# A change to a kernel

A Trainium2 kernel in raw Bass. Each change is traced through the code before it is run; then its result is given, and at the end why.

## The inputs

From the reference program:

~~~python
kernel_name = 'mk_gnn_preln_d1_gnn_r64_0b2905'
_drawn_inputs = setup_inputs
def setup_inputs(seed: int=0):
    np.random.seed(seed)
    _w = jnp.asarray
    def _rec_inputs():
        import jax
        import jax.numpy as jnp
        _gk = jax.random.key(seed)
        x = -0.000202 + 1 * jax.random.normal(jax.random.fold_in(_gk, 1), (100000, 64), jnp.float32)
        src = jax.random.randint(jax.random.fold_in(_gk, 2), (50000,), 0, 100000, jnp.int32)
        dst = jax.random.randint(jax.random.fold_in(_gk, 3), (50000,), 0, 100000, jnp.int32)
        _o = jnp.argsort(dst, stable=True)
        src = src[_o]
        dst = dst[_o]
        edge_attr_16 = 0.000196303 + 1.00016 * jax.random.normal(jax.random.fold_in(_gk, 11), (50000, 16), jnp.float32)
        return (x, src, dst, edge_attr_16)
    x, src, dst, edge_attr_16 = _rec_inputs()
    def _L0_gnn_setup():
        import jax, jax.numpy as jnp
        import numpy as np
        N, E = (100000, 25000)
        IN_DIM, OUT_DIM, EDGE_DIM, H = (64, 64, 16, 4)
        HD = OUT_DIM // H
        NEG_SLOPE = 0.2
        EPS_SOFTMAX = 1e-08
        EPS_LN = 1e-05
        key = jax.random.key(seed)
        ks = jax.random.split(key, 8)
        return {'x': jax.random.normal(ks[0], (N, IN_DIM), jnp.float32), 'edge_index': jax.random.randint(ks[1], (2, E), 0, N, jnp.int64 if jax.config.jax_enable_x64 else jnp.int32), 'edge_attr': jax.random.normal(ks[2], (E, EDGE_DIM), jnp.float32), 'W_node': jax.random.normal(ks[3], (IN_DIM, OUT_DIM), jnp.float32) / np.sqrt(IN_DIM), 'W_edge': jax.random.normal(ks[4], (EDGE_DIM, H), jnp.float32) / np.sqrt(EDGE_DIM), 'attn_src': jax.random.normal(ks[5], (H, HD), jnp.float32), 'attn_dst': jax.random.normal(ks[6], (H, HD), jnp.float32), 'ln_gamma': jnp.ones((OUT_DIM,), jnp.float32), 'ln_beta': jnp.zeros((OUT_DIM,), jnp.float32)}
    _L0_gnn_all = _L0_gnn_setup()
    _L0_gnn_in = {k: v for k, v in _L0_gnn_all.items() if k in ('W_node', 'W_edge', 'attn_src', 'attn_dst', 'ln_gamma', 'ln_beta')}
    del _L0_gnn_all
    return {'x': x, 'src': src, 'dst': dst, 'edge_attr_16': edge_attr_16, 'L0_gnn_W_node': _L0_gnn_in['W_node'], 'L0_gnn_W_edge': _L0_gnn_in['W_edge'], 'L0_gnn_attn_src': _L0_gnn_in['attn_src'], 'L0_gnn_attn_dst': _L0_gnn_in['attn_dst'], 'L0_gnn_ln_gamma': _L0_gnn_in['ln_gamma'], 'L0_gnn_ln_beta': _L0_gnn_in['ln_beta']}
def setup_inputs(seed=0):
    import zlib
    import numpy as np
    out = dict(_drawn_inputs(seed))
    spreads = {'L0_gnn_ln_gamma': (1.0, 0.2), 'L0_gnn_ln_beta': (0.0, 0.1)}
    factors = {'L0_gnn_attn_dst': 13.022, 'edge_attr_16': 2.869, 'L0_gnn_W_edge': 2.807}
    for name, (base, spread) in spreads.items():
        noise = np.random.default_rng([zlib.crc32(name.encode()), seed]).standard_normal(out[name].shape)
        drawn = base * np.exp(spread * noise) if base else spread * noise
        out[name] = jnp.asarray(drawn.astype(out[name].dtype))
    for name, factor in factors.items():
        out[name] = (out[name] * factor).astype(out[name].dtype)
    return out
~~~

## The kernel

This version passes the check below. Parts that the changes do not touch are left out, as marked.

~~~python
# ... lines 1 to 7 stand in the diff
    def enter(self, step, first, per_step):
        self.before, self.per_step = self.base + self.n, per_step
        self.base, self.n = per_step * step + (self.before - per_step * first), 0
    def leave(self, turns):
        assert self.n == self.per_step, (self.n, self.per_step)
        self.base, self.n = self.before + self.per_step * turns, 0
    def link(self, instruction):
        instruction.then_inc(self.sem, 1)
        self.n += 1
        self.engine.wait_ge(self.sem, self.base + self.n)
def wait(engine, sem, value):
    if not (isinstance(value, int) and value <= 0):
        engine.wait_ge(sem, value)
class Unit:
    def __init__(self, u, kind, idx, turn, slot, ring, half=0):
        self.u, self.kind, self.idx, self.turn = u, kind, idx, turn
        self.slot, self.ring, self.half = slot, ring, half
def gnn_layer_kernel(nc, x, src, dst, edge_attr, w_node, w_edge, attn_src, attn_dst, gamma, beta, out):
    f32, i32 = mybir.dt.float32, mybir.dt.int32
    ALU, ACT, AX = mybir.AluOpType, mybir.ActivationFunctionType, mybir.AxisListType
    P = 128
    N, F = x.shape
    E, ED = edge_attr.shape
    H = w_edge.shape[1]
    HD = F // H
    EPS_LN, EPS_SOFTMAX, NEG_SLOPE = 1e-5, 1e-8, 0.2
    U = 14
    EDGES = -(-E // (P * U)) * U
    CHUNKS = EDGES // U
    LAST_E = E - (P - 1) * EDGES
    ROWS = N // P // 2 * 2
    DC = 2 * U
    REST = ROWS - (CHUNKS - 1) * DC
    TAIL = N - P * ROWS
# ... lines 42 to 47 stand in the diff
    G = F + H
    BANK = 512
    UH = U // 2
    SQUARES = BANK + UH * G
    assert U * F <= SQUARES and SQUARES + U <= 2 * BANK and UH * G <= BANK and UH % 2 == 1
    ctx = ExitStack()
    with ctx:
        def sb(name, shape, dt=f32):
            return ctx.enter_context(nc.sbuf_tensor(name, shape, dt))
        def sem(name):
# ... lines 58 to 71 stand in the diff
        fix_f = sb("fix_f", [P, 4])
        ident = sb("ident", [P, P])
        center = sb("center", [P, P])
# ... lines 75 to 77 left out
        w_pair_edge = sb("w_pair_edge", [P, 2, 2, G])
        first_h = sb("first_h", [P, F])
        first_x = sb("first_x", [P, F])
        fix_row = sb("fix_row", [P, F])
        fix_tmp = sb("fix_tmp", [P, F])
        fix_stat = sb("fix_stat", [P, 8])
        ones_pair = sb("ones_pair", [P, 2])
# ... lines 85 to 93 stand in the diff
        xT = sb("xT", [P, 2, U * F])
        squares = sb("squares", [P, 2, U * F])
        relu = sb("relu", [P, 2, U * F])
        attn_b = relu[:, 0, 0:2 * F].rearrange("p (n f) -> p n f", n=2)
        attn_w = relu[:, 1, 0:2 * F].rearrange("p (n f) -> p n f", n=2)
        work = sb("work", [P, 2, U * F])
        var = sb("var", [P, 2, U])
        part = sb("part", [P, 2, U])
# ... lines 102 to 108 stand in the diff
        peak = sb("peak", [P, H, U + 1])
        args = sb("args", [P, 2, H, U])
        exps = sb("exps", [P, 2, H, U])
        decay4 = sb("decay4", [P, H, U + 1])
        inv = sb("inv", [P, H, U])
        mean = sb("mean", [P, U])
        peak_t = sb("peak_t", [P, H, U])
        head_add = sb("head_add", [P, G + H])
        head_sum = sb("head_sum", [P, G])
        head_peak = sb("head_peak", [P, H])
        R = G * (U + 1)
        decay = nodes[:, 0:R].rearrange("p (g k) -> p g k", g=G)
        terms = nodes[:, R:2 * R].rearrange("p (g k) -> p g k", g=G)
        sums = nodes[:, 2 * R:3 * R].rearrange("p (g k) -> p g k", g=G)
        psT = ctx.enter_context(nc.psum_tensor("psT", [P, 1024], f32))
        psC = ctx.enter_context(nc.psum_tensor("psC", [P, 1024], f32))
        psH = [ctx.enter_context(nc.psum_tensor(f"psH{r}", [P, 1024], f32)) for r in range(2)]
# ... lines 126 to 136 stand in the diff
        pool_const = sem("pool_const")
        const_ready = sem("const_ready")
        flags_ready = sem("flags_ready")
        turned = sem("turned")
        turned_copied = sem("turned_copied")
# ... lines 142 to 157 left out
        final_done = sem("final_done")
# ... lines 159 to 172 left out
        PER_GATHER = 16 * U
        def unit1(s, i):
            if isinstance(s, int) and 6 * s + i >= UNITS:
                return unit2(0, 6 * s + i - UNITS)
            it, k = divmod(i, 3)
# ... lines 178 to 186 stand in the diff
        out_tail = out[P * ROWS:N, :].rearrange("(p j) f -> p (j f)", j=2)
        ends = relu[:, :, :].rearrange("p r c -> p (r c)")[:, 0:5 * G].rearrange("p (n g) -> p n g", n=5)
# ... lines 189 to 210 stand in the diff
            sp.dma_start(w_two[F:P, :], w_node).then_inc(weights_in, 16)
            for n, a in enumerate((attn_src, attn_dst)):
                sp.dma_start(attn_b[:, n, :], a.rearrange("h d -> (h d)").partition_broadcast(P)).then_inc(weights_in, 16)
            sp.dma_start(gamma_b[:, :], gamma.partition_broadcast(P)).then_inc(weights_in, 16)
# ... lines 215 to 233 stand in the diff
                    if t + 2 < CHUNKS - 1:
                        load_nodes(unit1(0, 3 * (t + 2) + i))
                    elif t + 2 == CHUNKS - 1:
                        base, at = DC * F, (CHUNKS - 1) * DC * F
                        if i == 1:
                            sp.dma_start(nodes[:, base:base + U * F], x_main[:, at:at + U * F]).then_inc(nodes_in[1][0], 16)
                            continue
# ... lines 241 to 246 stand in the diff
            sp.dma_start(out_main[:, at + U * F:ROWS * F],
                         done_rows[:, 1, 0:left, :].rearrange("p j f -> p (j f)")).then_inc(rows_stored[1], 16)
            sp.dma_start(out_tail, done_rows[0:PT, 1, left:left + 2, :].rearrange("p j f -> p (j f)"))\
                .then_inc(rows_stored[1], 16)
            for half in range(2):
# ... lines 252 to 350 stand in the diff
                last.then_inc(turned, 1)
            def take_mean(u):
                pe.wait_ge(turned_copied, u.u + 1)
                pe.wait_ge(relu_ready, u.u)
                for a in range(0, U * F, 512):
                    b = min(a + 512, U * F)
                    last = nc.tensor.matmul(psC[:, a:b], center[:, :], xT[:, u.ring, a:b], start=True, stop=True)
                last.then_inc(centered, 1)
            def project(u):
                pe.wait_ge(relu_ready, u.u + 1)
                pe.wait_ge(h_free, u.u + 1)
                ps = psH[u.ring]
                def edge_rows(m, first, end):
                    at = 2 * m + first
                    col = at * G if at < UH else BANK + (at - UH) * G
                    w = w_pair_edge[:, int(u.kind == "dst"), first:end].rearrange("p r g -> p (r g)")
                    nc.tensor.matmul(ps[:, col:col + (end - first) * G], relu[:, u.ring, m * P:(m + 1) * P], w,
                                     start=True, stop=True)
                for m in range(U // 2):
                    if u.kind == "node":
                        nc.tensor.matmul(ps[:, m * P:(m + 1) * P], relu[:, u.ring, m * P:(m + 1) * P],
                                         w_pair_centered[:, :], start=True, stop=True)
                    elif 2 * m + 1 == UH:
                        edge_rows(m, 0, 1)
                        edge_rows(m, 1, 2)
                    else:
                        edge_rows(m, 0, 2)
                    last = nc.tensor.matmul(ps[:, SQUARES + 2 * m:SQUARES + 2 * (m + 1)],
                                            squares[:, u.ring, m * P:(m + 1) * P], ones_pair[:, :],
                                            start=True, stop=True)
# ... lines 381 to 406 stand in the diff
            last.then_inc(ends_turned, 1)
            pe.wait_ge(totals_ready, 1)
            nc.tensor.transpose(psC[:, 0:G], totals[:, :], ident[0:G, 0:G]).then_inc(totals_turned, 1)
        @block.scalar
        def _(act):
            def copy_turned(u):
                act.wait_ge(turned, u.u + 1)
                nc.scalar.copy(xT[:, u.ring, :], psT[:, 0:U * F]).then_inc(turned_copied, 1)
            def square_and_relu(u):
                act.wait_ge(centered, u.u + 1)
                nc.scalar.square(squares[:, u.ring, :], psC[:, 0:U * F])
                nc.scalar.activation(relu[:, u.ring, :], psC[:, 0:U * F], ACT.Relu).then_inc(relu_ready, 1)
            def square_h(u):
                act.wait_ge(h_ready, u.u + 1)
                if u.kind == "node":
                    nc.scalar.square(work[:, u.ring, :], psH[u.ring][:, 0:U * F]).then_inc(h_squared, 1)
            def root(u):
                act.wait_ge(var_ready, u.u + 1)
                nc.scalar.sqrt(std[:, u.ring, :], var[:, u.ring, :]).then_inc(std_ready, 1)
# ... lines 426 to 447 left out
            def chunk(u, ahead):
                root(u)
                act.wait_ge(args_ready, u.idx + 1)
                nc.scalar.activation(exps[:, :, :, :], args[:, :, :, :], ACT.Exp).then_inc(exps_ready, 1)
                act.wait_ge(decay_ready, u.idx + 1)
# ... lines 453 to 455 left out
                nc.scalar.copy(decay[:, F:G, :], decay4[:, :, :]).then_inc(decay_long, 1)
# ... lines 457 to 459 left out
                act.wait_ge(y_centered, u.idx + 1)
                nc.scalar.square(work[:, 1, :], done_rows[:, u.slot].rearrange("p j f -> p (j f)")).then_inc(y_squared, 1)
                act.wait_ge(var2_ready, u.idx + 1)
# ... lines 463 to 465 left out
            with act.Fori(0, STEPS - 1) as s:
                for j in range(2):
                    chunk(unit2(s, j), unit2(s, j + 1))
            chunk(unit2(STEPS - 1, 0), unit2(STEPS - 1, 1))
            chunk(unit2(STEPS - 1, 1), None)
            act.wait_ge(ends_turned, 1)
            nc.scalar.copy(ends_t[:, 0:4, :].rearrange("p n q -> p (n q)"), psT[0:G, 0:512])
            nc.scalar.copy(ends_t[:, 4, :], psT[0:G, 512:512 + P]).then_inc(ends_turned, 1)
# ... lines 474 to 479 left out
        @block.vector
        def _(dve):
# ... lines 482 to 490 stand in the diff
            link(V.memset(ones_pair[:, :], 0.0))
            for r in range(2):
# ... lines 493 to 496 left out
            V.tensor_tensor(center[:, :], center[:, :], ident[:, :], ALU.add)
            dve.wait_ge(weights_in, 7 * 16)
            link(V.tensor_reduce(w_row[:, 0:1], w_two[:, :], AX.X, ALU.add))
            V.tensor_scalar(w_row[:, 1:2], w_row[:, 0:1], 1.0 / F, None, ALU.mult)
            for n in range(2):
                V.tensor_tensor(attn_w[:, n, :], w_two[:, :], attn_b[:, n, :], ALU.mult)
            link(V.memset(w_row[:, 2:3], 0.0))
            for r in range(2):
# ... lines 505 to 507 left out
                for n in range(2):
                    V.tensor_copy(w_pair_edge[lo:lo + F, n, r, 0:F], w_two[lo:lo + F, :])
                    last = V.tensor_reduce(w_pair_edge[lo:lo + F, n, r, F:G],
                                           attn_w[lo:lo + F, n, :].rearrange("p (h d) -> p h d", h=H), AX.X, ALU.add)
            last.then_inc(const_ready, 1)
# ... lines 513 to 517 left out
            dve.wait_ge(dst_in, 5 * 16)
            link(V.tensor_copy(dst_f[:, :], dst_int[:, :]))
            link(V.memset(dst_f[0:1, 0:1], -1.0))
# ... lines 521 to 527 stand in the diff
            V.tensor_tensor(head_end[:, :], head[:, 0:EDGES], head[:, 1:EDGES + 1], ALU.subtract)
            link(V.tensor_tensor(flag, flag, head[:, 0:EDGES], ALU.is_gt))
            link(V.scalar_tensor_tensor(flag, here, NONE, flag, ALU.subtract, ALU.mult))
            V.tensor_scalar(scatter_idx[:, :], flag, NONE, None, ALU.add)
            link(V.tensor_tensor(fix_f[:, 0:1], here[:, EDGES - 1:EDGES], nxt[:, EDGES - 1:EDGES], ALU.is_equal))
            link(V.tensor_tensor(fix_f[:, 1:2], fix_f[:, 0:1], head[:, EDGES - 1:EDGES], ALU.mult))
            link(V.tensor_tensor(fix_f[:, 2:3], head[:, 0:1], fix_f[:, 1:2], ALU.is_gt))
            link(V.scalar_tensor_tensor(fix_f[:, 3:4], here[:, 0:1], NONE, fix_f[:, 2:3], ALU.subtract, ALU.mult))
            V.tensor_scalar(fix_idx[:, :], fix_f[:, 3:4], NONE, None, ALU.add).then_inc(flags_ready, 1)
            def variances(u):
                dve.wait_ge(h_ready, u.u + 1)
                sq = psH[u.ring][:, SQUARES:SQUARES + U]
                if u.kind != "node":
                    V.tensor_scalar(var[:, u.ring, :], sq, 1.0 / F, EPS_LN, ALU.mult, ALU.add).then_inc(var_ready, 1)
                    return
                dve.wait_ge(h_squared, u.idx * 2 + (u.half + 1))
                V.tensor_scalar(part[:, 0, :], sq, EPS_LN / F, EPS_LN * EPS_LN, ALU.mult, ALU.add)
                link(V.tensor_reduce(part[:, 1, :], work[:, u.ring, :].rearrange("p (j f) -> p j f", f=F), AX.X, ALU.add))
                V.scalar_tensor_tensor(var[:, u.ring, :], part[:, 1, :], 1.0 / F, part[:, 0, :],
                                       ALU.mult, ALU.add).then_inc(var_ready, 1)
            def wide(ap, n=F):
                return ap.unsqueeze(2).broadcast_to([P, U, n])
            def every(ap):
                return ap.unsqueeze(1).broadcast_to([P, U, F])
            def edges_of(u):
                return psH[u.ring][:, :].rearrange("p (b c) -> p b c", b=2)[:, :, 0:UH * G]\
                    .rearrange("p b (j g) -> p b j g", g=G)
            def halves(ap):
                return ap.rearrange("p (b j) f -> p b j f", b=2)
            def wide_halves(ap, n):
                return ap.rearrange("p (b j) -> p b j", b=2).unsqueeze(3).broadcast_to([P, 2, UH, n])
            def scale(u):
                dve.wait_ge(std_ready, u.u + 1)
# ... lines 561 to 568 stand in the diff
                wait(dve, rows_stored[u.half], 16 * u.idx)
                V.tensor_tensor(done_rows[:, u.half], psH[u.ring][:, 0:U * F].rearrange("p (j f) -> p j f", f=F),
                                wide(rstd[:, u.ring, :]), ALU.mult).then_inc(h_free, 1)
            def add_residual(u):
                if u.kind == "src":
                    return
                y = done_rows[:, u.half]
                x_rows = nodes_v[:, u.slot, u.half * U:(u.half + 1) * U, :]
                dve.wait_ge(h_free, u.u + 3)
# ... lines 578 to 600 stand in the diff
                return ap.unsqueeze(2).broadcast_to([P, H, HD, U])
            def output(u, n):
                y = done_rows[:, u.slot, :, :]
# ... lines 604 to 613 stand in the diff
                dve.wait_ge(h_free, u.u + 3)
                link(V.tensor_tensor(y, y, agg, ALU.add))
                link(V.tensor_reduce(mean[:, :], y, AX.X, ALU.add))
                link(V.tensor_scalar(mean[:, :], mean[:, :], 1.0 / F, None, ALU.mult))
                V.tensor_tensor(y, y, wide(mean[:, :]), ALU.subtract).then_inc(y_centered, 1)
                dve.wait_ge(y_squared, n)
                link(V.tensor_reduce(part[:, 1, :], work[:, 1, :].rearrange("p (j f) -> p j f", f=F), AX.X, ALU.add))
                V.tensor_scalar(var[:, 1, :], part[:, 1, :], 1.0 / F, EPS_LN, ALU.mult, ALU.add).then_inc(var2_ready, 1)
                dve.wait_ge(std2_ready, n)
                link(V.reciprocal(rstd[:, 1, :], std[:, 1, :]))
# ... lines 624 to 647 stand in the diff
                                          cont4[:, :, :].rearrange("p h k -> p (h k)"),
                                          score[:, :, :].rearrange("p h k -> p (h k)"), 0.0, ALU.mult, ALU.max))
# ... lines 650 to 652 left out
                dve.wait_ge(exps_ready, u.idx + 1)
                V.tensor_tensor(decay4[:, :, 1:U + 1], exps[:, 1], cont4[:, :, 1:U + 1], ALU.mult).then_inc(decay_ready, 1)
                V.tensor_copy(terms[:, F:G, 1:U + 1], exps[:, 0])
                for h in range(H):
                    last = V.tensor_tensor(terms[:, h * HD:(h + 1) * HD, 1:U + 1],
                                           src_rows[:, at, h * HD:(h + 1) * HD].rearrange("p k d -> p d k"),
                                           exps[:, 0, h, :].unsqueeze(1).broadcast_to([P, HD, U]), ALU.mult)
                link(last)
                dve.wait_ge(decay_long, u.idx + 1)
# ... lines 662 to 674 left out
                for h in range(H):
                    last = V.tensor_tensor(agg[:, h * HD:(h + 1) * HD, :], sums[:, h * HD:(h + 1) * HD, 1:U + 1],
# ... lines 677 to 694 left out
            V.tensor_copy(ends[:, 4, :], head[:, EDGES - 1:EDGES].broadcast_to([P, G])).then_inc(ends_ready, 1)
# ... lines 696 to 712 left out
            V.tensor_tensor(totals, line[:, 9, 0:P], line[:, 10, 0:P], ALU.add).then_inc(totals_ready, 1)
# ... lines 714 to 725 left out
            V.tensor_scalar(fix_stat[:, 3:4], fix_stat[:, 2:3], 1.0 / F, EPS_LN, ALU.mult, ALU.add).then_inc(fix_var, 1)
# ... lines 727 to 730 left out
            V.tensor_tensor(fix_row[:, :], fix_row[:, :], first_x[:, :], ALU.add).then_inc(fix_done, 1)
# ... lines 732 to 748 left out
~~~

## The check

Each version is built for the chip and then run in the instruction-level simulator with its race detector on. The run must end, and the outputs must be finite and agree with the reference within bounds. A version can fail by a data race, a semaphore race, a deadlock, NaN or inf, wrong values, a read of memory that it has not written, or a refusal by the build. The simulator fills memory that was never written with NaN and refuses most reads of bytes that still belong to an earlier tile.

## Change 1, to the kernel above

~~~diff
--- before.py
+++ after.py
@@ -1,7 +1,8 @@
 import concourse.bass as bass
 from concourse import mybir
 from contextlib import ExitStack
-OWN_CHUNK = 21
+OWN_STEP = 24
+OWN_CHUNK = 19
 class Steps:
     def __init__(self, engine, sem):
         self.engine, self.sem, self.base, self.n = engine, sem, 0, 0
@@ -42,6 +43,10 @@
     PT = TAIL // 2
     assert CHUNKS % 2 == 0 and 0 < LAST_E <= EDGES and U < REST and REST + 2 <= DC and TAIL % 2 == 0
     UNITS = 3 * CHUNKS
+    SLOTS = 4
+    TURNS = CHUNKS // SLOTS
+    FULL_A = LAST_E // U
+    assert CHUNKS % SLOTS == 0 and FULL_A < CHUNKS - 2 and FULL_A % 2 == 1 and LAST_E % U
     STEPS = CHUNKS // 2
     ROWS_A = 112
     NONE = float(1 << 20)
@@ -58,14 +63,12 @@
             return ctx.enter_context(nc.semaphore(name))
         src_rows = sb("src_rows", [P, EDGES, F])
         src_score = sb("src_score", [P, EDGES, H])
-        attr = sb("attr", [P, EDGES, ED])
-        src_idx = sb("src_idx", [P, EDGES], i32)
+        row_idx = sb("row_idx", [P, 2 * EDGES], i32)
         dst_int = sb("dst_int", [P, EDGES + 2], i32)
         dst_f = sb("dst_f", [P, EDGES + 2])
         continues = sb("continues", [P, EDGES])
         head = sb("head", [P, EDGES + 1])
         head_end = sb("head_end", [P, EDGES])
-        gather_idx = sb("gather_idx", [P, EDGES], i32)
         scatter_idx = sb("scatter_idx", [P, EDGES], i32)
         flag = dst_int[:, 0:EDGES].bitcast(f32)
         fix_idx = sb("fix_idx", [P, 1], i32)
@@ -85,9 +88,10 @@
         gamma_b = sb("gamma_b", [P, F])
         beta_b = sb("beta_b", [P, F])
         wedge_b = sb("wedge_b", [P, ED, H])
-        idx_now = sb("idx_now", [P, 2, U], i32)
-        out_idx_now = sb("out_idx_now", [P, 2, U], i32)
-        gathered = sb("gathered", [P, 2, U, F])
+        idx_now = sb("idx_now", [P, SLOTS, U], i32)
+        out_idx_now = sb("out_idx_now", [P, SLOTS, U], i32)
+        gathered = sb("gathered", [P, SLOTS, U, F])
+        attr = sb("attr", [P, 2, U, ED])
         nodes = sb("nodes", [P, 2 * DC * F])
         nodes_v = nodes[:, :].rearrange("p (s j f) -> p s j f", s=2, f=F)
         done_rows = sb("done_rows", [P, 2, U, F])
@@ -102,7 +106,7 @@
         std = sb("std", [P, 2, U])
         rstd = sb("rstd", [P, 2, U])
         dscore = sb("dscore", [P, H, U])
-        escore = sb("escore", [P, H, U])
+        sscore = sb("sscore", [P, U, H])
         raw = sb("raw", [P, H, U])
         score = sb("score", [P, H, U + 1])
         cont4 = sb("cont4", [P, H, U + 1])
@@ -126,11 +130,13 @@
         weights_in = sem("weights_in")
         src_in = sem("src_in")
         dst_in = sem("dst_in")
-        attr_in = sem("attr_in")
+        attr_in = [sem(f"attr_in{s}") for s in range(2)]
+        attr_end_in = sem("attr_end_in")
         nodes_in = [[sem(f"nodes_in{s}{h}") for h in range(2)] for s in range(2)]
-        rows_gathered = [sem(f"rows_gathered{s}") for s in range(2)]
+        rows_gathered = [sem(f"rows_gathered{s}") for s in range(SLOTS)]
+        units_gathered = sem("units_gathered")
         rows_stored = [sem(f"rows_stored{s}") for s in range(2)]
-        rows_scattered = [sem(f"rows_scattered{s}") for s in range(2)]
+        rows_scattered = [sem(f"rows_scattered{s}") for s in range(SLOTS)]
         pads_set = sem("pads_set")
         idx_staged = sem("idx_staged")
         out_idx_staged = sem("out_idx_staged")
@@ -178,9 +184,8 @@
             return Unit(s * 6 + i, "node" if k else "src", s * 2 + it, s + it // 2, it % 2, i % 2, max(k - 1, 0))
         def unit2(s, j):
             return Unit(s * 2 + (UNITS + j), "dst", s * 2 + j, s + j // 2, j % 2, j % 2)
-        def partition_rows(dram, width):
-            return dram[0:(P - 1) * EDGES].rearrange("(p k) -> p k", p=P - 1) if width == 1 else \
-                dram[0:(P - 1) * EDGES, :].rearrange("(p k) d -> p k d", p=P - 1)
+        attr_main = edge_attr[0:(P - 1) * EDGES, :].rearrange("(p k) d -> p (k d)", p=P - 1)
+        attr_last = edge_attr[(P - 1) * EDGES:E, :].rearrange("k d -> (k d)")
         x_main = x[0:P * ROWS, :].rearrange("(p j) f -> p (j f)", j=ROWS)
         x_tail = x[P * ROWS:N, :].rearrange("(p j) f -> p (j f)", j=2)
         out_main = out[0:P * ROWS, :].rearrange("(p j) f -> p (j f)", j=ROWS)
@@ -189,22 +194,34 @@
         ends_t = squares[0:G, :, :].rearrange("p r c -> p (r c)")[:, 0:5 * P].rearrange("p (n q) -> p n q", n=5)
         line = xT[0:G, :, :].rearrange("p r c -> p (r c)")[:, 0:12 * (P + 1)].rearrange("p (n q) -> p n q", n=12)
         totals = line[:, 11, 0:P]
+        def gathered_rows(u):
+            return gathered[:, bass.ds(u.idx % SLOTS, 1)].rearrange("p s k f -> p (s k) f")
         def ends_ps(n):
             return psT[0:G, n * P:(n + 1) * P] if n < 4 else psT[0:G, 512:512 + P]
         @block.sync
         def _(sp):
-            def edge_parts(tile, dram, width, done):
-                full = partition_rows(dram, width)
+            def edge_parts(tile, dram, done):
+                full = dram[0:(P - 1) * EDGES].rearrange("(p k) -> p k", p=P - 1)
                 sp.dma_start(tile[0:ROWS_A], full[0:ROWS_A]).then_inc(done, 16)
                 sp.dma_start(tile[ROWS_A:P - 1], full[ROWS_A:P - 1]).then_inc(done, 16)
-                last = dram[(P - 1) * EDGES:E] if width == 1 else dram[(P - 1) * EDGES:E, :]
-                sp.dma_start(tile[P - 1:P, 0:LAST_E], last.unsqueeze(0)).then_inc(done, 16)
+                sp.dma_start(tile[P - 1:P, 0:LAST_E], dram[(P - 1) * EDGES:E].unsqueeze(0)).then_inc(done, 16)
+            def load_attr(u, last_rows):
+                to = attr[:, u.slot].rearrange("p k d -> p (k d)")
+                cols = bass.ds(u.idx * (U * ED), U * ED)
+                sp.dma_start(to[0:ROWS_A], attr_main[0:ROWS_A, cols]).then_inc(attr_in[u.slot], 16)
+                sp.dma_start(to[ROWS_A:P - 1], attr_main[ROWS_A:P - 1, cols]).then_inc(attr_in[u.slot], 16)
+                if last_rows:
+                    sp.dma_start(to[P - 1:P, 0:last_rows * ED],
+                                 attr_last[bass.ds(u.idx * (U * ED), last_rows * ED)].unsqueeze(0))\
+                        .then_inc(attr_in[u.slot], 16)
+                else:
+                    sp.sem_inc(attr_in[u.slot], 16)
             def load_nodes(u):
                 to = (2 * u.slot + u.half) * (U * F)
                 sp.dma_start(nodes[:, to:to + U * F], x_main[:, bass.ds(u.idx * (DC * F) + u.half * (U * F), U * F)])\
                     .then_inc(nodes_in[u.slot][u.half], 16)
-            sp.wait_ge(pads_set, 3)
-            edge_parts(src_idx[:, :], src, 1, src_in)
+            sp.wait_ge(pads_set, 2)
+            edge_parts(row_idx[:, 0:EDGES], src, src_in)
             for i in (1, 2, 4, 5):
                 load_nodes(unit1(0, i))
             sp.dma_start(w_two[0:F, :], w_node).then_inc(weights_in, 16)
@@ -215,19 +232,27 @@
             sp.dma_start(beta_b[:, :], beta.partition_broadcast(P)).then_inc(weights_in, 16)
             sp.dma_start(wedge_b[:, :, :].rearrange("p d h -> p (d h)"),
                          w_edge.rearrange("d h -> (d h)").partition_broadcast(P)).then_inc(weights_in, 16)
-            edge_parts(dst_int[:, 1:EDGES + 1], dst, 1, dst_in)
+            for i in (0, 3):
+                load_attr(unit1(0, i), U)
+            edge_parts(dst_int[:, 1:EDGES + 1], dst, dst_in)
             for to, at in ((dst_int[1:P, 0:1], EDGES - 1), (dst_int[0:P - 1, EDGES + 1:EDGES + 2], EDGES)):
                 step = dst[at:at + (P - 2) * EDGES + 1:EDGES]
                 sp.dma_start(to, step.unsqueeze(1), allow_slow_non_contiguous=True).then_inc(dst_in, 16)
-            edge_parts(attr[:, :, :], edge_attr, ED, attr_in)
             def store(u):
                 sp.wait_ge(rows_done, u.idx * 2 + (u.half + 1))
                 sp.dma_start(out_main[:, bass.ds(u.idx * (DC * F) + u.half * (U * F), U * F)],
                              done_rows[:, u.half].rearrange("p j f -> p (j f)")).then_inc(rows_stored[u.half], 16)
-            with sp.Fori(0, STEPS - 2) as s:
-                for i in (1, 2, 4, 5):
-                    store(unit1(s, i))
-                    load_nodes(unit1(s, i + 6))
+            def turn_over(s, last_rows):
+                for k in range(2):
+                    for i in (3 * k + 1, 3 * k + 2):
+                        store(unit1(s, i))
+                        load_nodes(unit1(s, i + 6))
+                    load_attr(unit1(s, 3 * k + 6), last_rows[k])
+            with sp.Fori(0, FULL_A // 2 - 1) as s:
+                turn_over(s, (U, U))
+            turn_over(FULL_A // 2 - 1, (U, LAST_E % U))
+            with sp.Fori(FULL_A // 2, STEPS - 2) as s:
+                turn_over(s, (0, 0))
             for t in range(CHUNKS - 4, CHUNKS - 1):
                 for i in (1, 2):
                     store(unit1(0, 3 * t + i))
@@ -241,6 +266,8 @@
                         sp.dma_start(nodes[:, base + U * F:base + REST * F], x_main[:, at + U * F:ROWS * F])\
                             .then_inc(nodes_in[1][1], 16)
                         sp.dma_start(nodes[0:PT, base + REST * F:base + (REST + 2) * F], x_tail).then_inc(nodes_in[1][1], 16)
+                if t + 2 < CHUNKS:
+                    load_attr(unit1(0, 3 * (t + 2)), 0)
             at, left = (CHUNKS - 1) * DC * F, REST - U
             store(unit1(0, UNITS - 2))
             sp.wait_ge(rows_done, 2 * CHUNKS)
@@ -252,99 +279,103 @@
                 sp.wait_ge(rows_stored[half], 16 * (CHUNKS + half))
         @block.gpsimd
         def _(pool):
-            def stage_gather(idx, u):
-                wait(pool, rows_gathered[u.slot], PER_GATHER * (u.turn + (STEPS if u.kind == "dst" else 0)))
-                nc.gpsimd.tensor_copy(idx_now[:, u.slot, :], idx[:, bass.ds(u.idx * U, U)]).then_inc(idx_staged, 1)
-            def stage_scatter(u):
-                wait(pool, rows_scattered[u.slot], PER_GATHER * u.turn)
-                nc.gpsimd.tensor_copy(out_idx_now[:, u.slot, :],
-                                      scatter_idx[:, bass.ds(u.idx * U, U)]).then_inc(out_idx_staged, 1)
-            def gather(u, prepare):
+            def group(transfer, meanwhile):
+                for k in range(U):
+                    if k == 4:
+                        meanwhile()
+                    transfer(k)
+            def gather(slot, meanwhile):
+                group(lambda k: nc.gpsimd.indirect_dma_start(
+                    out=gathered[:, slot, k, :], out_offset=None, in_=x[:, :],
+                    in_offset=bass.IndirectOffsetOnAxis(ap=idx_now[:, slot, k:k + 1], axis=0),
+                    bounds_check=N - 1, oob_is_err=False).then_inc(rows_gathered[slot], 16), meanwhile)
+            def scatter(slot, place, meanwhile):
+                pool.sem_clear(rows_scattered[slot])
+                group(lambda k: nc.gpsimd.indirect_dma_start(
+                    out=out[:, :],
+                    out_offset=bass.IndirectOffsetOnAxis(ap=out_idx_now[:, place, k:k + 1], axis=0),
+                    in_=gathered[:, slot, k, :], in_offset=None,
+                    bounds_check=N - 1, oob_is_err=False).then_inc(rows_scattered[slot], 16), meanwhile)
+            def report(slot):
+                pool.wait_ge(rows_gathered[slot], PER_GATHER)
+                pool.sem_clear(rows_gathered[slot])
+                pool.sem_inc(units_gathered, 1)
+            def stage(now, indices, unit, first, end):
+                nc.gpsimd.tensor_copy(now[:, first:end, :].rearrange("p s k -> p (s k)"),
+                                      indices[:, bass.ds(unit * U, (end - first) * U)]).then_inc(idx_staged, 1)
                 pool.wait_ge(idx_staged, 1)
                 pool.sem_clear(idx_staged)
-                for k in range(U):
-                    if k == U - 1:
-                        prepare()
-                    nc.gpsimd.indirect_dma_start(
-                        out=gathered[:, u.slot, k, :], out_offset=None, in_=x[:, :],
-                        in_offset=bass.IndirectOffsetOnAxis(ap=idx_now[:, u.slot, k:k + 1], axis=0),
-                        bounds_check=N - 1, oob_is_err=False).then_inc(rows_gathered[u.slot], 16)
-            def scatter(u, prepare):
-                pool.wait_ge(out_idx_staged, 1)
-                pool.sem_clear(out_idx_staged)
-                for k in range(U):
-                    if k == U - 1:
-                        prepare()
-                    nc.gpsimd.indirect_dma_start(
-                        out=out[:, :],
-                        out_offset=bass.IndirectOffsetOnAxis(ap=out_idx_now[:, u.slot, k:k + 1], axis=0),
-                        in_=done_rows[:, u.slot, k, :], in_offset=None,
-                        bounds_check=N - 1, oob_is_err=False).then_inc(rows_scattered[u.slot], 16)
-            def next_src(u):
-                pool.wait_ge(turned, u.u - 5)
-                stage_gather(src_idx, u)
             pool.wait_ge(src_in, 48)
-            stage_gather(src_idx, unit1(0, 0))
-            gather(unit1(0, 0), lambda: stage_gather(src_idx, unit1(0, 3)))
+            stage(idx_now, row_idx, 0, 0, SLOTS)
+            gather(0, lambda: None)
             nc.gpsimd.memset(ident[:, :], 0.0).then_inc(pool_const, 1)
             pool.wait_ge(pool_const, 1)
             nc.gpsimd.affine_select(out=ident[:, :], in_=ident[:, :], compare_op=ALU.not_equal, fill=1.0, base=0,
                                     pattern=[[-1, P]], channel_multiplier=1).then_inc(pool_const, 1)
-            gather(unit1(0, 3), lambda: next_src(unit1(0, 6)))
-            with pool.Fori(0, STEPS - 2) as s:
-                for i in (6, 9):
-                    gather(unit1(s, i), lambda: next_src(unit1(s, i + 3)))
-            def next_dst(u):
-                pool.wait_ge(flags_ready, 1)
-                pool.wait_ge(turned, UNITS - 5 + 3 * u.slot)
-                stage_gather(gather_idx, u)
-            gather(unit1(STEPS - 1, 0), lambda: next_src(unit1(STEPS - 1, 3)))
-            gather(unit1(STEPS - 1, 3), lambda: next_dst(unit2(0, 0)))
-            gather(unit2(0, 0), lambda: next_dst(unit2(0, 1)))
-            def next_gather(u):
-                pool.wait_ge(final_done, u.idx - 1)
-                stage_gather(gather_idx, u)
-            def next_scatter(u):
-                pool.wait_ge(final_done, u.idx + 1)
-                stage_scatter(u)
-            gather(unit2(0, 1), lambda: None)
-            next_gather(unit2(0, 2))
+            for slot in range(1, SLOTS - 1):
+                gather(slot, lambda: report(slot - 1))
+            pool.wait_ge(flags_ready, 1)
+            def before_turn(turn):
+                pool.wait_ge(turned, 3 * SLOTS * (turn - 1) + 1)
+                report(SLOTS - 2)
+                stage(idx_now, row_idx, turn * SLOTS, 0, SLOTS - 1)
+            def within_turn(turn, slot):
+                pool.wait_ge(turned, 3 * SLOTS * (turn - 1) + (3 * slot + 4))
+                report((slot - 1) % SLOTS)
+                if slot == 0:
+                    stage(idx_now, row_idx, turn * SLOTS + (SLOTS - 1), SLOTS - 1, SLOTS)
+            gather(SLOTS - 1, lambda: before_turn(1))
+            with pool.Fori(1, TURNS) as turn:
+                for slot in range(SLOTS - 1):
+                    gather(slot, lambda: within_turn(turn, slot))
+                gather(SLOTS - 1, lambda: before_turn(turn + 1))
+            for slot in range(SLOTS - 1):
+                gather(slot, lambda: within_turn(TURNS, slot))
+            gather(SLOTS - 1, lambda: report(SLOTS - 2))
+            stage(out_idx_now, scatter_idx, 0, SLOTS - 1, SLOTS)
+            stage(out_idx_now, scatter_idx, 1, 0, SLOTS - 1)
             for half in range(2):
                 pool.wait_ge(rows_stored[half], 16 * (CHUNKS + half))
-            def gather_and_scatter(s, j):
-                gather(unit2(s, j + 2), lambda: next_scatter(unit2(s, j)))
-                scatter(unit2(s, j), lambda: next_gather(unit2(s, j + 3)))
-            for j in range(2):
-                gather_and_scatter(0, j)
-            with pool.Fori(1, STEPS - 2) as s:
-                for j in range(2):
-                    gather_and_scatter(s, j)
-            gather_and_scatter(STEPS - 2, 0)
-            gather(unit2(0, CHUNKS - 1), lambda: next_scatter(unit2(0, CHUNKS - 3)))
-            scatter(unit2(0, CHUNKS - 3), lambda: next_scatter(unit2(0, CHUNKS - 2)))
-            scatter(unit2(0, CHUNKS - 2), lambda: None)
-            next_scatter(unit2(0, CHUNKS - 1))
-            scatter(unit2(0, CHUNKS - 1), lambda: None)
+            pool.wait_ge(final_done, 1)
+            scatter(0, SLOTS - 1, lambda: None)
+            def while_scattering(turn, place):
+                report((place - 1) % SLOTS)
+                if place == 0:
+                    stage(idx_now, row_idx, turn * SLOTS + (CHUNKS + SLOTS), 0, SLOTS)
+            def while_gathering(turn, place):
+                if place == 0:
+                    stage(out_idx_now, scatter_idx, turn * SLOTS + SLOTS, SLOTS - 1, SLOTS)
+                elif place == SLOTS - 1:
+                    stage(out_idx_now, scatter_idx, turn * SLOTS + (SLOTS + 1), 0, SLOTS - 1)
+            with pool.Fori(0, TURNS - 1) as turn:
+                for place in range(SLOTS):
+                    pool.wait_ge(final_done, turn * SLOTS + (place + 2))
+                    scatter((place + 1) % SLOTS, place, lambda: while_scattering(turn, place))
+                    pool.wait_ge(rows_scattered[place], PER_GATHER)
+                    gather(place, lambda: while_gathering(turn, place))
+            for place in range(SLOTS - 1):
+                pool.wait_ge(final_done, CHUNKS - SLOTS + place + 2)
+                scatter(place + 1, place, lambda: report(SLOTS - 1) if place == 0 else None)
             pool.wait_ge(fix_done, 1)
             nc.gpsimd.indirect_dma_start(
                 out=out[:, :], out_offset=bass.IndirectOffsetOnAxis(ap=fix_idx[:, 0:1], axis=0),
                 in_=fix_row[:, :], in_offset=None, bounds_check=N - 1, oob_is_err=False).then_inc(fix_scattered, 16)
-            for slot in range(2):
-                pool.wait_ge(rows_scattered[slot], PER_GATHER * STEPS)
+            for slot in range(SLOTS):
+                pool.wait_ge(rows_scattered[slot], PER_GATHER)
             pool.wait_ge(fix_scattered, 16)
         @block.tensor
         def _(pe):
-            def turn(u):
-                if u.kind == "src":
-                    pe.wait_ge(rows_gathered[u.slot], PER_GATHER * (u.turn + 1))
-                elif u.kind == "dst":
-                    pe.wait_ge(rows_gathered[u.slot], PER_GATHER * (u.turn + 1 + STEPS))
+            def turn(u, slot):
+                if u.kind != "node":
+                    pe.wait_ge(units_gathered, u.idx + (1 if u.kind == "src" else CHUNKS + 1))
                 else:
                     last = isinstance(u.idx, int) and u.u == UNITS - 1
                     pe.wait_ge(nodes_in[u.slot][u.half], 16 * (u.turn + 1 + last))
                 pe.wait_ge(turned_copied, u.u)
-                rows = gathered[:, u.slot] if u.kind != "node" else \
-                    nodes_v[:, u.slot, u.half * U:(u.half + 1) * U, :]
+                if u.kind != "node":
+                    rows = gathered[:, slot]
+                else:
+                    rows = nodes_v[:, u.slot, u.half * U:(u.half + 1) * U, :]
                 for m in range(U // 2):
                     last = nc.tensor.transpose(psT[:, m * P:(m + 1) * P],
                                                rows[:, 2 * m:2 * m + 2, :].rearrange("p j f -> p (j f)"), ident[:, :])
@@ -381,26 +412,28 @@
                 last.then_inc(h_ready, 1)
             pe.sem_inc(h_free, 2)
             pe.wait_ge(pool_const, 2)
-            turn(unit1(0, 0))
-            turn(unit1(0, 1))
+            turn(unit1(0, 0), 0)
+            turn(unit1(0, 1), None)
             pe.wait_ge(const_ready, 1)
             take_mean(unit1(0, 0))
-            with pe.Fori(0, STEPS - 1) as s:
-                for i in range(6):
-                    turn(unit1(s, i + 2))
+            with pe.Fori(0, TURNS - 1) as t:
+                for i in range(3 * SLOTS):
+                    turn(unit1(t * (SLOTS // 2), i + 2), (i + 2) // 3 % SLOTS)
+                    take_mean(unit1(t * (SLOTS // 2), i + 1))
+                    project(unit1(t * (SLOTS // 2), i))
+            for i in range(3 * SLOTS):
+                s = STEPS - SLOTS // 2
+                if i + 2 < 3 * SLOTS:
+                    turn(unit1(s, i + 2), (i + 2) // 3)
+                if i + 1 < 3 * SLOTS:
                     take_mean(unit1(s, i + 1))
-                    project(unit1(s, i))
-            for i in range(6):
-                if i < 4:
-                    turn(unit1(STEPS - 1, i + 2))
-                if i < 5:
-                    take_mean(unit1(STEPS - 1, i + 1))
-                project(unit1(STEPS - 1, i))
-            with pe.Fori(0, STEPS) as s:
-                for j in range(2):
-                    turn(unit2(s, j))
-                    take_mean(unit2(s, j))
-                    project(unit2(s, j))
+                project(unit1(s, i))
+            with pe.Fori(0, TURNS) as t:
+                for j in range(SLOTS):
+                    u = unit2(t * (SLOTS // 2), j)
+                    turn(u, j)
+                    take_mean(u)
+                    project(u)
             pe.wait_ge(ends_ready, 1)
             for n in range(5):
                 last = nc.tensor.transpose(ends_ps(n), ends[:, n, :], ident[:, :])
@@ -482,9 +515,8 @@
             V = nc.vector
             own = Steps(dve, dve_steps)
             link = own.link
-            V.memset(src_idx[96:P, :], 0).then_inc(pads_set, 1)
+            V.memset(row_idx[96:P, 0:EDGES], 0).then_inc(pads_set, 1)
             V.memset(dst_int[:, :], int(NONE)).then_inc(pads_set, 1)
-            V.memset(attr[96:P, LAST_E:, :], 0.0).then_inc(pads_set, 1)
             V.memset(center[:, :], 0.0)
             V.memset(w_pair_centered[:, :], 0.0)
             V.memset(w_pair_edge[:, :, :, :], 0.0)
@@ -521,7 +553,7 @@
             here, prev, nxt = dst_f[:, 1:EDGES + 1], dst_f[:, 0:EDGES], dst_f[:, 2:EDGES + 2]
             V.tensor_tensor(continues[:, :], here, prev, ALU.is_equal)
             V.tensor_scalar(head[:, 0:EDGES], here, dst_f[:, 0:1], None, ALU.is_equal)
-            V.tensor_scalar(gather_idx[:, :], here, float(N - 1), None, ALU.min)
+            V.tensor_scalar(row_idx[:, EDGES:2 * EDGES], here, float(N - 1), None, ALU.min)
             link(V.tensor_tensor(flag, here, nxt, ALU.not_equal))
             V.memset(continues[:, 0:1], 0.0)
             link(V.memset(head[:, EDGES:EDGES + 1], 0.0))
@@ -561,8 +593,9 @@
                 link(V.reciprocal(rstd[:, u.ring, :], std[:, u.ring, :]))
                 if u.kind == "src":
                     at = bass.ds(u.idx * U, U)
-                    V.tensor_tensor(halves(src_score[:, at, :]), edges_of(u)[:, :, :, F:G],
-                                    wide_halves(rstd[:, u.ring, :], H), ALU.mult)
+                    link(V.tensor_tensor(halves(sscore[:, :, :]), edges_of(u)[:, :, :, F:G],
+                                         wide_halves(rstd[:, u.ring, :], H), ALU.mult))
+                    V.tensor_tensor(src_score[:, at, :], src_score[:, at, :], sscore[:, :, :], ALU.add)
                     V.tensor_tensor(halves(src_rows[:, at, :]), edges_of(u)[:, :, :, 0:F],
                                     wide_halves(rstd[:, u.ring, :], F), ALU.mult).then_inc(h_free, 1)
                     return
@@ -578,23 +611,33 @@
                 link(V.tensor_tensor(y, y, every(gamma_b[:, :]), ALU.mult))
                 link(V.tensor_tensor(y, y, every(beta_b[:, :]), ALU.add))
                 V.tensor_tensor(y, y, x_rows, ALU.add).then_inc(rows_done, 1)
+            def attribute_scores(u):
+                if u.kind != "src":
+                    return
+                dve.wait_ge(attr_in[u.slot], 48 * (u.turn + 1))
+                tmp = work[:, u.ring, :].rearrange("p (k h d) -> p k h d", h=H, d=ED)
+                link(V.tensor_tensor(tmp, attr[:, u.slot].unsqueeze(2).broadcast_to([P, U, H, ED]),
+                                     wedge_b[:, :, :].rearrange("p d h -> p h d").unsqueeze(1)
+                                     .broadcast_to([P, U, H, ED]), ALU.mult))
+                link(V.tensor_reduce(src_score[:, bass.ds(u.idx * U, U), :], tmp, AX.X, ALU.add))
             def step(s, i):
                 variances(unit1(s, i))
                 add_residual(unit1(s, i - 1))
+                attribute_scores(unit1(s, i))
                 scale(unit1(s, i))
             variances(unit1(0, 0))
+            attribute_scores(unit1(0, 0))
             scale(unit1(0, 0))
             for i in range(1, 7):
                 step(0, i)
             with dve.Fori(1, STEPS - 1) as s:
-                own.enter(s, 1, 6 + 4 * 3)
+                own.enter(s, 1, OWN_STEP)
                 for i in range(1, 7):
                     step(s, i)
                 own.leave(STEPS - 2)
             for i in range(1, 6):
                 step(STEPS - 1, i)
             add_residual(unit1(STEPS - 1, 5))
-            dve.wait_ge(attr_in, 48)
             dve.wait_ge(rows_done, 2 * CHUNKS)
             link(V.memset(sums[:, :, U:U + 1], 0.0))
             def heads(ap):
@@ -604,10 +647,8 @@
                 agg = work[:, 0, :].rearrange("p (j f) -> p j f", f=F)
                 if isinstance(u.idx, int) and u.idx < 2:
                     dve.wait_ge(rows_stored[u.slot], 16 * (CHUNKS + u.slot))
-                else:
-                    dve.wait_ge(rows_scattered[u.slot], PER_GATHER * u.turn)
                 if isinstance(u.idx, int) and u.idx == 0:
-                    V.tensor_copy(first_x[:, :], gathered[:, u.slot, 0, :])
+                    V.tensor_copy(first_x[:, :], gathered[:, 0, 0, :])
                     V.tensor_scalar(first_h[:, :], edges_of(u)[:, 0, 0, 0:F], rstd[:, 0, 0:1], None, ALU.mult)
                 V.tensor_tensor(halves(y), edges_of(u)[:, :, :, 0:F], wide_halves(rstd[:, 0, :], F),
                                 ALU.mult).then_inc(h_free, 1)
@@ -624,24 +665,19 @@
                 link(V.tensor_tensor(y, y, wide(rstd[:, 1, :]), ALU.mult))
                 link(V.tensor_tensor(y, y, every(gamma_b[:, :]), ALU.mult))
                 link(V.tensor_tensor(y, y, every(beta_b[:, :]), ALU.add))
-                V.tensor_tensor(y, y, gathered[:, u.slot, :, :], ALU.add).then_inc(final_done, 1)
+                V.tensor_tensor(gathered_rows(u), y, gathered_rows(u), ALU.add).then_inc(final_done, 1)
             def chunk(u):
                 at = bass.ds(u.idx * U, U)
-                tmp = work[:, 1, :].rearrange("p (k h d) -> p k h d", h=H, d=ED)
                 V.tensor_copy(score[:, :, 0:1], peak[:, :, U:U + 1])
                 V.tensor_copy(terms[:, :, 0:1], sums[:, :, U:U + 1])
                 V.tensor_copy(cont4[:, :, 1:U + 1], continues[:, at].unsqueeze(1).broadcast_to([P, H, U]))
-                link(V.tensor_tensor(tmp, attr[:, at, :].unsqueeze(2).broadcast_to([P, U, H, ED]),
-                                     wedge_b[:, :, :].rearrange("p d h -> p h d").unsqueeze(1)
-                                     .broadcast_to([P, U, H, ED]), ALU.mult))
-                link(V.tensor_reduce(escore[:, :, :].rearrange("p h k -> p k h"), tmp, AX.X, ALU.add))
-                V.tensor_tensor(raw[:, :, :], src_score[:, at, :].rearrange("p k h -> p h k"), escore[:, :, :], ALU.add)
                 variances(u)
                 dve.wait_ge(std_ready, u.u + 1)
                 link(V.reciprocal(rstd[:, 0, :], std[:, u.ring, :]))
                 link(V.tensor_tensor(dscore[:, :, :].rearrange("p h (b j) -> p b j h", b=2),
                                      edges_of(u)[:, :, :, F:G], wide_halves(rstd[:, 0, :], H), ALU.mult))
-                link(V.tensor_tensor(raw[:, :, :], raw[:, :, :], dscore[:, :, :], ALU.add))
+                link(V.tensor_tensor(raw[:, :, :], src_score[:, at, :].rearrange("p k h -> p h k"), dscore[:, :, :],
+                                     ALU.add))
                 link(V.scalar_tensor_tensor(score[:, :, 1:U + 1], raw[:, :, :], NEG_SLOPE, raw[:, :, :],
                                             ALU.mult, ALU.max))
                 link(V.tensor_tensor_scan(peak[:, :, :].rearrange("p h k -> p (h k)"),
~~~

### Trace

1. Hunks in order.
 - Constants: `OWN_STEP = 24`, `OWN_CHUNK` 21→19.
 - Sizes: `SLOTS`, `TURNS`, `FULL_A`.
 - Buffers: `attr` shrinks to two chunk slots, `row_idx` merges two index tables, `idx_now`, `out_idx_now` and `gathered` get four slots, and `sscore` replaces `escore`.
 - Semaphores: `attr_in[2]`, `units_gathered`, four each of `rows_gathered` and `rows_scattered`.
 - SP: `load_attr`, `turn_over`.
 - Pool: a new schedule that scatters out of `gathered`.
 - PE: waits on `units_gathered`; loops cover four chunks.
 - DVE: `attribute_scores` moves to the first pass, and the final sum is written into `gathered`.

2. Numbers. E=50000, U=14: EDGES=392, CHUNKS=28, LAST_E=216, STEPS=14, UNITS=84, ROWS=780, REST=24. TURNS=7, and FULL_A=15 is odd and below 26; 216%14=6. The asserts hold. SBUF: `attr` falls from 25088 to 1792 bytes per partition and `gathered` grows by 7168, so the total shrinks.

3. Do the link counts match? Per src unit, `scale` gains one link and `attribute_scores` two. With two src units a step, 18+6=24. `chunk` loses the two links of the product and reduction, so 21−2=19. Both agree.

4. Attribute loads. The start loads chunks 0 and 1. `turn_over` for s=0..5 loads chunks 2..13 with U rows. s=6 loads chunk 14 (rows 196..209) and chunk 15 with 6 rows (elements 3360..3455 of 3456). s=7..11 loads 16..25, and t=24, 25 load 26 and 27. None is missing or out of bounds.

5. Can partition 127 read unwritten bytes, now that the memset of `attr` is gone? Slots 0 and 1 are first filled with U rows there, by chunks 0 and 1. Later padding reads old finite rows. Those edges have dst NONE, form their own run and scatter to an index beyond N−1, so the changed score reaches no output row.

6. Can a load overwrite `attr` too early? The load of chunk 2s+k+2 follows `store(unit1(s, 3k+2))`, which waits `rows_done`. That comes from `add_residual` of the same chunk, after its linked `attribute_scores`. The DVE waits 48*(turn+1), exactly the three increments (or two plus `sp.sem_inc(..., 16)`). The next set cannot start before that wait has passed, so no increment of another set helps to meet it. For deadlock: `step(s,3)` calls `add_residual` of unit 2 before `attribute_scores` of unit 3, and chunk 2's load needs only chunk 0's `rows_done`. No cycle.

7. `tmp` is now `work[:, u.ring]`, which ACT's `square_h` also writes. Unit 3 uses ring 1; ACT writes ring 1 next for unit 5. That needs `h_ready`, and `project(5)` waits `h_free` ≥ 6, which is 2 plus the scales of units 0..3. Unit 0 against unit 2: `h_free` ≥ 3, so scale 0 is done. Older ACT writes were consumed by `variances` of node units, behind `h_squared`. Ordered both ways. The shape fits: 14*4*16=896.

8. `src_score`: the reduction is linked, then `sscore` is linked, then the add in place. The Trainium skill warns that a DVE read after a DVE write needs a semaphore; `link` supplies one each time. In `chunk`, the copies into `score`, `terms` and `cont4` lost the link after them, but `link(V.reciprocal(rstd...` comes before their uses.

9. Pool, first pass. Units 0..3 are staged; slots 0, 1, 2 are gathered with reports 0, 1. `flags_ready` depends on SP loads and DVE setup as far as printed, and `pool_const` was raised already. Within gather 3, `before_turn(1)` waits `turned` ≥ 1, which needs `units_gathered` ≥ 1, reported. It reports slot 2 and restages places 0..2, whose gathers have all completed.
 Turn 1: slot 0 waits `turned` ≥ 4 (unit 3, needs 2 reported: yes), reports 3, restages place 3. Slot 1 waits 7 (needs 3: yes); slot 2 waits 10 (needs 4: yes); `before_turn(2)` waits 13 (needs 5: yes, slot 0 was reported in slot 1's gather). Each wait also covers the next overwritten `gathered` slot.
 Last: `before_turn(7)` waits 73 and stages units 28..30, which start at column 392 of `row_idx`, the dst half. Turn 7 waits 76, 79, 82, so slot 3 is refilled after chunk 27 (unit 81) was turned.

10. Pool, second pass. `out_idx_now` place of chunk c is (c+3)%4: place 3 holds chunk 0, places 0..2 hold 1..3. Turn 0, place 0: `final_done` ≥ 2, scatter slot 1, report 3 (32 reported), stage units 32..35 with all gathers finished. Then `rows_scattered[0]` ≥ 224 and gather slot 0; place 3 is restaged with chunk 4 after chunk 0's scatter ended. Place 1: `final_done` ≥ 3, report 0 gives 33. Place 3: `final_done` ≥ 5 needs 33, already given. Places 0..2 are restaged after the waits on `rows_scattered[1..3]`.
 Middle, turn 3: place 0 waits 14 (chunk 13, report 42, made at place 2 before) and stages units 44..47.
 Turn 5 stages units 52..55 of 56 and output chunks 24..27. The tail waits 26, 27, 28; chunk 27's report comes within the first of these scatters.

11. Are the clears racing? `rows_gathered` is cleared only after the full 224, before that slot's next gather. `rows_scattered[1]` is waited at place 1 and cleared at place 0 of the next turn; slot 0 is waited at place 0 and cleared at place 3. Each clear therefore finds a finished group. `units_gathered` has one incrementer.

12. PE. Loop t=0..5 turns units 12t+2..12t+13 with slot (i+2)//3%4, the chunk modulo 4; the epilogue with s=12 turns 74..83, and unit 83 keeps the extra tail wait because its index is an int. The dst loop uses `gathered[:, j]` for chunk 4t+j and waits for 29+idx reports.

13. DVE output. The removed `rows_scattered` wait guarded `done_rows`, which the scatter no longer reads; chunks 0 and 1 still wait `rows_stored`. ACT's read of `done_rows` ends before `y_squared`. The final add updates `gathered_rows(u)` after PE's transpose (via `h_ready`) and after `first_x` was copied; linked operations stand between. Could a gather overwrite that slot? Pool waits `final_done`, then the completed scatter.

14. `u.idx % SLOTS` under a runtime loop needs register expressions with a remainder; the Trainium skill does not say. The unrolling of DVE's dst loop is in omitted lines, so neither gives a printed fault.

15. Weighing: no ordering, count or range breaks. The riskiest new access is the gather into a slot whose bytes are still being scattered; `pool.wait_ge(rows_scattered[place], PER_GATHER)` closes it. What remains is the builder's handling of the remainder in a slice. The forecast is a pass.

Verdict before the run: it passes the check (chance of passing: 83 in 100).

### Result

The version deadlocked.

~~~text
DeadlockException: Deadlock detected!
simulate(): machine quiescent with 6 timeline(s) still parked — deadlock:
  The program has branches, so an instruction said to be still to come may never run.
  Core 0: PL is stuck at I-523 (DMACopy, kernel.py:288): it waits for descriptor-ring space: Sem111 is 0 and must be >= 448.
  Core 0: SP is stuck at I-3730 (FusedRegOps, just before kernel.py:243): rows_done (Sem136) is 12 and must be >= 13. DVE I-2927 (TensorTensor, kernel.py:613) adds 1 on each pass of its loop, and DVE is stuck in that loop at I-3776; 7 more instructions would add to it.
  Core 0: ACT is stuck at I-2486 (TensorCopy, kernel.py:447): turned (Sem127) is 21 and must be >= 22. PE I-1582 (Matmult, kernel.py:380) adds 1 on each pass of its loop, and PE is stuck in that loop at I-1808; 25 more instructions would add to it.
  Core 0: PE is stuck at I-1808 (RegisterAlu, just before kernel.py:380): units_gathered (Sem114) is 7 and must be >= 8. PL I-538 (ISA, kernel.py:301) adds 1 on each pass of its loop, and PL is stuck in that loop at I-523; 12 more instructions would add to it.
  Core 0: DVE is stuck at I-3776 (FusedRegOps, just before kernel.py:576): h_ready (Sem131) is 19 and must be >= 20. PE I-1605 (Matmult, kernel.py:409) adds 1 on each pass of its loop, and PE is stuck in that loop at I-1808; 27 more instructions would add to it.
~~~

## Trying a fix

Pool waits at a gather's `indirect_dma_start` for ring space: Sem111 is 0, 448 wanted. Counting declarations back from `units_gathered` (Sem114), Sem111 is `rows_gathered[1]`. Slot 1 has had two groups, 2*14*16=448, but `report` cleared the semaphore after each 224. The wanted value thus likely counts increments across the clear, so it cannot arrive. Reports stop at 7, so PE waits for 8; ACT, DVE and SP wait behind PE. The change set this off with `pool.sem_clear(rows_gathered[slot])`; `pool.sem_clear(rows_scattered[slot])` makes the same slip. A repair can keep these DMA completion semaphores rising and wait for running totals, as the passing kernel did. Merely raising one wait would leave the ring's target unreachable, so both clears go.

~~~diff
--- before.py
+++ after.py
@@ -291,5 +291,4 @@
                     bounds_check=N - 1, oob_is_err=False).then_inc(rows_gathered[slot], 16), meanwhile)
             def scatter(slot, place, meanwhile):
-                pool.sem_clear(rows_scattered[slot])
                 group(lambda k: nc.gpsimd.indirect_dma_start(
                     out=out[:, :],
@@ -297,7 +296,6 @@
                     in_=gathered[:, slot, k, :], in_offset=None,
                     bounds_check=N - 1, oob_is_err=False).then_inc(rows_scattered[slot], 16), meanwhile)
-            def report(slot):
-                pool.wait_ge(rows_gathered[slot], PER_GATHER)
-                pool.sem_clear(rows_gathered[slot])
+            def report(slot, groups):
+                pool.wait_ge(rows_gathered[slot], PER_GATHER * groups)
                 pool.sem_inc(units_gathered, 1)
             def stage(now, indices, unit, first, end):
@@ -314,13 +312,13 @@
                                     pattern=[[-1, P]], channel_multiplier=1).then_inc(pool_const, 1)
             for slot in range(1, SLOTS - 1):
-                gather(slot, lambda: report(slot - 1))
+                gather(slot, lambda: report(slot - 1, 1))
             pool.wait_ge(flags_ready, 1)
             def before_turn(turn):
                 pool.wait_ge(turned, 3 * SLOTS * (turn - 1) + 1)
-                report(SLOTS - 2)
+                report(SLOTS - 2, turn)
                 stage(idx_now, row_idx, turn * SLOTS, 0, SLOTS - 1)
             def within_turn(turn, slot):
                 pool.wait_ge(turned, 3 * SLOTS * (turn - 1) + (3 * slot + 4))
-                report((slot - 1) % SLOTS)
+                report((slot - 1) % SLOTS, turn + (1 if slot else 0))
                 if slot == 0:
                     stage(idx_now, row_idx, turn * SLOTS + (SLOTS - 1), SLOTS - 1, SLOTS)
@@ -332,5 +330,5 @@
             for slot in range(SLOTS - 1):
                 gather(slot, lambda: within_turn(TURNS, slot))
-            gather(SLOTS - 1, lambda: report(SLOTS - 2))
+            gather(SLOTS - 1, lambda: report(SLOTS - 2, TURNS + 1))
             stage(out_idx_now, scatter_idx, 0, SLOTS - 1, SLOTS)
             stage(out_idx_now, scatter_idx, 1, 0, SLOTS - 1)
@@ -340,5 +338,5 @@
             scatter(0, SLOTS - 1, lambda: None)
             def while_scattering(turn, place):
-                report((place - 1) % SLOTS)
+                report((place - 1) % SLOTS, turn + (TURNS + (2 if place else 1)))
                 if place == 0:
                     stage(idx_now, row_idx, turn * SLOTS + (CHUNKS + SLOTS), 0, SLOTS)
@@ -352,9 +350,9 @@
                     pool.wait_ge(final_done, turn * SLOTS + (place + 2))
                     scatter((place + 1) % SLOTS, place, lambda: while_scattering(turn, place))
-                    pool.wait_ge(rows_scattered[place], PER_GATHER)
+                    pool.wait_ge(rows_scattered[place], PER_GATHER * (turn + 1))
                     gather(place, lambda: while_gathering(turn, place))
             for place in range(SLOTS - 1):
                 pool.wait_ge(final_done, CHUNKS - SLOTS + place + 2)
-                scatter(place + 1, place, lambda: report(SLOTS - 1) if place == 0 else None)
+                scatter(place + 1, place, lambda: report(SLOTS - 1, 2 * TURNS) if place == 0 else None)
             pool.wait_ge(fix_done, 1)
             nc.gpsimd.indirect_dma_start(
@@ -362,5 +360,5 @@
                 in_=fix_row[:, :], in_offset=None, bounds_check=N - 1, oob_is_err=False).then_inc(fix_scattered, 16)
             for slot in range(SLOTS):
-                pool.wait_ge(rows_scattered[slot], PER_GATHER)
+                pool.wait_ge(rows_scattered[slot], PER_GATHER * TURNS)
             pool.wait_ge(fix_scattered, 16)
         @block.tensor
~~~

With no clear, every ring target is reached when the transfers finish. Each slot gets 14 gather groups and 7 scatter groups, so the last waits are 3136 and 1568. Every wait precedes the next group on its semaphore, so no uncounted increment helps it. The risk is an off-by-one in a group number; recounting gives 8 gather groups per slot before the second pass and six more in its loop. The second pass has not run yet and may hide another fault. A pass is likely. Chance of passing: 84 in 100.

The patched version passed the check.

The pass bears out that clearing the DMA semaphores caused the deadlock, and it agrees with the count of 14 gather and 7 scatter groups per slot; the patched version was not run on a chip. It cures the fault without added order: each total is waited for where the single group was, and all four slots stay. It gives up only the two clears. The scatter hunks were not tested alone.

## Why change 1 failed

The rule comes from the message: the space wait before a Pool gather, which the code does not write, is for a total of increments that runs on across clears. Before the change no printed line cleared a semaphore that a DMA raised, so such totals could be reached.

The Trainium skill's page "DMA: Bandwidth & Descriptors" places the software-generated descriptor rings in an SBUF carveout. Whether a chip reclaims ring space by these totals was not tested, so harm there is unclear.

The trace in hindsight. Step 11 drew the wrong conclusion from "Each clear therefore finds a finished group." Every group is indeed finished when its semaphore is cleared, but that does not make the clear safe. The step assumed that only the printed `wait_ge` calls read `rows_gathered`, and step 9 likewise let every gather issue freely. Neither asked what frees the ring space that a gather needs.

The diff showed the warning. Before it, the printed waits on gather and scatter semaphores grew with the turn, as in `PER_GATHER * (u.turn + 1)`, and the printed clears hit `idx_staged` and `out_idx_staged`, which compute instructions raise.

Step 10 has the same gap for `pool.sem_clear(rows_scattered[slot])`, which the failing run did not reach. Step 15 therefore was wrong that no count breaks, and it named the wrong risk. The order of reports in steps 9 and 10 holds: the patched version keeps it and passes.

To carry over. When a change starts clearing a semaphore that Pool-issued DMAs increment, check the hidden descriptor-ring wait as well as the written waits: in this checker it expects the running total, which a clear destroys.
